# A change to a kernel

A Trainium2 kernel in raw Bass. Each change is traced through the code before it is run; then its result is given, and at the end why.

## The inputs

From the reference program:

~~~python
kernel_name = 'mk_decoder_preln_d1_seqx_r8_33bf95'
~~~

The reference program's inputs, by name, type and shape:

~~~text
x: float32 [16, 56, 256]
ctx_2048: float32 [16, 1500, 256]
L0_attn_W_Q: float32 [16, 256, 128]
L0_attn_W_K: float32 [16, 256, 128]
L0_attn_W_V: float32 [16, 256, 128]
L0_attn_W_O: float32 [16, 128, 256]
L0_attn_b_Q: float32 [16, 128]
L0_attn_b_K: float32 [16, 128]
L0_attn_b_V: float32 [16, 128]
L0_attn_b_O: float32 [256]
L0_xattn_ln_w: float32 [256]
L0_xattn_ln_b: float32 [256]
L0_xattn_wq: float32 [2048, 256]
L0_xattn_wq_scale: float32 []
L0_xattn_q_in_scale: float32 [256]
L0_xattn_wqx: float32 [2048, 256]
L0_xattn_wqx_scale: float32 []
L0_xattn_qx_in_scale: float32 [256]
L0_xattn_wk: float32 [1024, 256]
L0_xattn_wk_scale: float32 []
L0_xattn_k_in_scale: float32 [256]
L0_xattn_wv: float32 [1024, 256]
L0_xattn_wv_scale: float32 []
L0_xattn_v_in_scale: float32 [256]
L0_xattn_w_kv_x: float32 [2048, 256]
L0_xattn_qln_w: float32 [128]
L0_xattn_qln_b: float32 [128]
L0_xattn_kln_w: float32 [128]
L0_xattn_kln_b: float32 [128]
L0_xattn_qxln_w: float32 [128]
L0_xattn_qxln_b: float32 [128]
L0_xattn_kxln_w: float32 [128]
L0_xattn_kxln_b: float32 [128]
L0_xattn_wproj: float32 [256, 4096]
L0_xattn_proj_w_scale: float32 []
L0_xattn_proj_in_scale: float32 []
L0_xattn_proj_smooth: float32 [4096]
L0_ffn_norm_w: float32 [256]
L0_ffn_gate_w: float32 [16, 256]
L0_ffn_gate_b: float32 [16]
L0_ffn_w1: float32 [16, 512, 256]
L0_ffn_b1: float32 [16, 512]
L0_ffn_w2: float32 [16, 256, 256]
L0_ffn_b2: float32 [16, 256]
~~~

## The kernel

This version passes the check below. Parts that the changes do not touch are left out, as marked.

~~~python
from contextlib import ExitStack
import numpy as np
import concourse.bass as bass
from concourse import mybir
F32 = mybir.dt.float32
F32R = mybir.dt.float32r
BF16 = mybir.dt.bfloat16
U16 = mybir.dt.uint16
ALU = mybir.AluOpType
ACT = mybir.ActivationFunctionType
AX_X = mybir.AxisListType.X
B, S, C = 16, 56, 256
SC = 1500
NH, G, D = 16, 8, 128
HPG = NH // G
KC = C // 128
PAIRS = B // 2
T2 = 2 * S
N = B * S
HH = 8
CH = 512
TT_C, NT_C = 125, 12
E, I, TOPK = 16, 256, 4
# ... lines 24 to 28 left out
V_LNW, V_LNB, V_QS, V_KS, V_QXS, V_VS, V_NW = 0, 2, 4, 6, 8, 10, 12
# ... lines 30 to 33 left out
R_BQKV, R_BO, R_GB = 0, 2 * 6 * CH, 2 * 6 * CH + C
NR = R_GB + E
class Phase(ExitStack):
    def __init__(self, nc):
        super().__init__()
        self.nc, self.sems = nc, []
# ... lines 40 to 42 left out
class Signal:
    def __init__(self, nc, ctx, name, per=1, primed=0):
        self.sem = nc.alloc_semaphore(name)
        ctx.sems.append(self.sem)
        self.per, self.primed = per, primed
    def at(self, i, k):
        return i * self.per + (k + self.primed)
class Chain:
    def __init__(self, eng, step):
        self.eng, self.step, self.i, self.n = eng, step, 0, 0
    def round(self, i):
        self.i, self.n = i, 0
    def __call__(self, ins):
        self.n += 1
        ins.then_inc(self.step.sem, 1)
        self.eng.wait_ge(self.step.sem, self.step.at(self.i, self.n))
    def end(self):
        assert self.n == self.step.per, (self.step.sem, self.n)
# ... lines 61 to 66 left out
def normalise_phase(nc, k, mode):
    with Phase(nc) as ctx:
        ctx.callback(ctx.clear)
        def sb(name, shape, dt=F32):
            return ctx.enter_context(nc.sbuf_tensor(f"{mode}_{name}", shape, dt))
# ... lines 72 to 75 left out
        shift = sb("shift", [T2, PAIRS])
# ... lines 77 to 81 left out
        dve_step = Signal(nc, ctx, mode + "_dve_step")
# ... lines 83 to 85 left out
        turned = Signal(nc, ctx, mode + "_turned")
# ... lines 87 to 93 left out
        with nc.Block() as block:
# ... lines 95 to 102 left out
            def _(dve):
                link = Chain(dve, dve_step)
                def norm(r, dst, src, scale_only=False):
# ... lines 106 to 117 left out
                    dve.sem_inc(pow_in.sem, 1)
# ... lines 119 to 128 left out
                if mode == "attn":
                    norm(0, xn, k.x)
                    dve.sem_inc(normed.sem, 1)
# ... lines 132 to 134 left out
                elif mode == "xattn":
                    norm(0, xn, k.x)
                    norm(1, xn, xn)
                    dve.sem_inc(normed.sem, 1)
# ... lines 139 to 142 left out
                    for n in range(4):
                        for c in range(KC):
                            ins = dve.tensor_scalar(y[:, c, :], lnt[:, c, :], rin[:, 2 * n + c:2 * n + c + 1],
                                                    None, ALU.mult)
                        link(ins)
                        link(quantise(dve, link, k.xq[:, n], y[:], work[:], m[:]))
                else:
                    norm(0, k.xh, k.x)
                    norm(1, xn, k.xh, scale_only=True)
                    dve.sem_inc(normed.sem, 1)
            @block.tensor
            def _(pe):
                pe.wait_ge(normed.sem, 1)
                for j in range(4):
                    for p in range(4):
                        pair, c = 4 * (j % 2) + p, j // 2
                        ins = pe.transpose(xt[j][:, p, 0:T2], xn[:, pair, c * 128:(c + 1) * 128],
                                           k.ident[0:T2, 0:T2])
                    ins.then_inc(turned.sem, 1)
            @block.scalar
            def _(act):
                for j in range(4):
                    act.wait_ge(turned.sem, j + 1)
                    c, t0 = j // 2, (j % 2) * 4 * T2
                    src = xt[j][:, :, 0:T2]
                    dst = (lnt if mode == "xattn" else k.xT)[:, c, t0:t0 + 4 * T2].rearrange("p (a b) -> p a b", a=4)
                    if mode == "attn":
                        ins = act.activation(dst, src, ACT.Copy)
                    elif mode == "xattn":
                        ins = act.activation(dst, src, ACT.Identity, scale=k.vec[:, V_LNW + c:V_LNW + c + 1],
                                             bias=k.vec[:, V_LNB + c:V_LNB + c + 1])
# ... lines 174 to 194 stand in the diff
        crossed = [sb(f"crossed{j}", [T2, CH]) for j in range(2)]
        tok = [sb(f"tok{j}", [T2, CH]) for j in range(2)]
        qkT = sb("qkT", [128, 2 * HH, T2])
        v = sb("v", [T2, HH, D])
        sc = [sb(f"sc{j}", [T2, 4, T2]) for j in range(2)]
        ab = [sb(f"ab{j}", [T2, 4, T2]) for j in range(2)]
        sg = [sb(f"sg{j}", [T2, 4, T2]) for j in range(2)]
        mx = sb("mx", [T2, 2, 4])
        sm = sb("sm", [T2, 2, 4])
        aT = [sb(f"aT{j}", [T2, 4, T2]) for j in range(2)]
        zT = sb("zT", [128, HH, T2])
        pj = [bank(f"pj{j}", [T2, CH]) for j in range(2)]
        tp = [bank(f"tp{j}", [128, 4, T2]) for j in range(2)]
# ... lines 208 to 389 stand in the diff
    INS = (V_QS, V_QS, V_KS, V_QXS, V_QXS, V_VS)
    OUTS = (V_SQ, V_SQ, V_SK, V_SQX, V_SQX, V_SV)
    LNW = (V_QLW, V_QLW, V_KLW, V_QXLW, V_QXLW)
    with Phase(nc) as ctx:
        ctx.callback(ctx.clear)
        def sb(name, shape, dt=F32):
            return ctx.enter_context(nc.sbuf_tensor(f"b{hh}_{name}", shape, dt))
        def bank(name, shape):
            return ctx.enter_context(nc.psum_tensor(f"b{hh}_{name}", shape, F32))
        def sig(name, per=1, primed=0):
            return Signal(nc, ctx, f"b{hh}_{name}", per, primed)
        w_raw = sb("w_raw", [128, 2, KC, CH])
        w_mean = sb("w_mean", [128, KC * 4])
        w_hi = sb("w_hi", [128, 6, KC, CH], F32R)
        w_lo = sb("w_lo", [128, 6, KC, CH], F32R)
        xq = sb("xq_pair", [128, 4, KC, T2], F32R)
        sq = [sb(f"sq{j}", [T2, CH]) for j in range(2)]
# ... lines 407 to 409 left out
        tok = [sb(f"tok{j}", [T2, CH]) for j in range(2)]
        qkT = sb("qkT", [128, HH + 4, T2])
        qxT = sb("qxT", [128, HH, T2])
        qxs = sb("qxs", [128, HH, T2])
        qx_hi = sb("qx_hi", [128, HH, T2], F32R)
        qx_lo = sb("qx_lo", [128, HH, T2], F32R)
        qb = sb("qb", [T2, HPG, 4])
        v = sb("v", [T2, 4, D])
        sc = [sb(f"sc{j}", [T2, 4, T2]) for j in range(2)]
        mx = sb("mx", [T2, 2, 4])
        sm = sb("sm", [T2, 2, 4])
        aT = [sb(f"aT{j}", [T2, 4, T2]) for j in range(2)]
# ... lines 422 to 425 left out
        pj = [bank(f"pj{j}", [T2, CH]) for j in range(3)]
        tp = [bank(f"tp{j}", [128, 4, T2]) for j in range(2)]
        ps = [bank(f"ps{j}", [T2, 4, T2]) for j in range(2)]
# ... lines 429 to 431 left out
        w_loaded, w_ready, w_hi_done, w_lo_done = sig("w_loaded"), sig("w_ready"), sig("w_hi_done"), sig("w_lo_done")
# ... lines 433 to 435 left out
        projected = sig("projected", 6, 1)
# ... lines 437 to 439 left out
        tok_done = sig("tok_done", 6, 1)
        turned = sig("turned", NTC + 2, 1)
        turned_read = sig("turned_read", NTC + 2, 1)
# ... lines 443 to 449 left out
        scored = sig("scored", 2, 1)
        masked = sig("masked", 2, 1)
        shifted = sig("shifted", 2)
        exped = sig("exped", 2)
        weighed = sig("weighed", 2)
        mixed = sig("mixed", 2, 1)
        mixed_read = sig("mixed_read", 2, 1)
        cq_done = sig("cq_done", 2)
        cq_stored = sig("cq_stored")
        dve_step = sig("dve_step", 0)
        with nc.Block() as block:
            @block.sync
            def _(sp):
                for c in range(6):
                    if c >= 2:
                        sp.wait_ge(w_lo_done.sem, c - 1)
                    sp.dma_start(w_raw[:, c % 2], k.d_xattn_w[hh, c]).then_inc(w_loaded.sem, 16)
                    sp.wait_ge(w_loaded.sem, 16 * (c + 1))
                sp.sem_inc(qx_stored.sem, 16)
                sp.sem_inc(cq_stored.sem, 16)
                with sp.Fori(0, PAIRS) as i:
                    sp.wait_ge(qx_lo_done.sem, qx_lo_done.at(i, 1))
                    sp.sem_inc(dma_begun.sem, 1)
                    sp.wait_ge(qb_done.sem, qb_done.at(i, 1))
                    sp.sem_inc(dma_begun.sem, 1)
# ... lines 475 to 499 left out
                    def unturn(c):
                        act.wait_ge(turned.sem, turned.at(i, c + 1))
                        if c == 0:
                            act.wait_ge(scored.sem, scored.at(i, 0))
                        if c == 3:
                            act.wait_ge(qb_done.sem, qb_done.at(i, 0))
                        dst = qkT[:, 4 * c:4 * c + 4, :] if c < 3 else qxT[:, 4 * (c - 3):4 * (c - 3) + 4, :]
                        act.activation(dst, tp[c % 2][:], ACT.Identity, scale=k.vec[:, LNW[c]:LNW[c] + 1],
                                       bias=k.vec[:, LNW[c] + 1:LNW[c] + 2]).then_inc(turned_read.sem, 1)
# ... lines 509 to 620 left out
                    def project(c):
                        pe.wait_ge(tok_done.sem, tok_done.at(i, max(c - 2, 0)))
                        for n in range(2 * KC):
                            w = (w_hi, w_lo)[n % 2]
                            ins = pe.matmul(pj[c % 3][:], xq[:, SRC[c], n // 2, :], w[:, c, n // 2, :],
                                            start=n == 0, stop=n == 2 * KC - 1)
                        ins.then_inc(projected.sem, 1)
                    def turn(c):
                        pe.wait_ge(tok_done.sem, tok_done.at(i, c + 1))
                        pe.wait_ge(turned_read.sem, turned_read.at(i, max(c - 1, 0)))
                        for h in range(4):
                            ins = pe.transpose(tp[c % 2][:, h, :], tok[c % 2][:, h * D:(h + 1) * D], k.ident[0:T2, 0:T2])
                        ins.then_inc(turned.sem, 1)
# ... lines 634 to 664 left out
def context_phase(nc, k):
    QN = HPG * S
    NS = G
    DT = 2 * TT_C
    ND = SC // DT
    PER = 4 * ND
# ... lines 671 to 673 left out
    with Phase(nc) as ctx:
        ctx.callback(ctx.clear)
        def sb(name, shape, dt=F32):
            return ctx.enter_context(nc.sbuf_tensor(f"c_{name}", shape, dt))
        def sig(name, per=1):
            return Signal(nc, ctx, f"c_{name}", per)
# ... lines 680 to 721 left out
        w_loaded, w_ready, w_hi_done, w_lo_done = sig("w_loaded"), sig("w_ready"), sig("w_hi_done"), sig("w_lo_done")
# ... lines 723 to 729 left out
        projected, squared, vared, powed = sig("projected", PER), sig("squared", PER), sig("vared", PER), sig("powed", PER)
        kn_done, k_turned = sig("kn_done", PER), sig("k_turned", PER)
        kT_hi_done, kT_lo_done = sig("kT_hi_done", PER), sig("kT_lo_done", PER)
        scored, biased, exped, rsum_done = sig("scored", NS), sig("biased", NS), sig("exped", NS), sig("rsum_done", NS)
        p_turned, PT_hi_done, PT_lo_done = sig("p_turned", 3 * NS), sig("PT_hi_done", 3 * NS), sig("PT_lo_done", 3 * NS)
        mixed = sig("mixed", 3 * NS)
# ... lines 736 to 740 left out
        def wait(eng, signal_of, b, n):
            if not isinstance(b, int) or signal_of.at(b, n) > 0:
                eng.wait_ge(signal_of.sem, signal_of.at(b, n))
        def there(b, m):
            return not isinstance(b, int) or 0 <= NS * b + m < NS * B
        def run(eng, body):
            body(0)
            with eng.Fori(1, B) as b:
                body(b)
            body(B)
# ... lines 751 to 833 left out
                    def exp(m):
                        if not there(b, m):
                            return
                        wait(act, biased, b, m + 1)
                        wait(act, p_turned, b, 3 * (m - 1))
                        act.activation(P[m % 2][:].rearrange("p (a t) -> p a t", a=3), scores, ACT.Exp, scale=SCALE,
                                       bias=ebias[:, m % 2:m % 2 + 1], accum_out=esum[:, m % 4:m % 4 + 1]).then_inc(exped.sem, 1)
# ... lines 841 to 1004 left out
                        def link(ins):
                            made[0] += 1
                            ins.then_inc(q_step.sem, 1)
                            wait(dve, q_step, b, made[0])
# ... lines 1009 to 1060 left out
                    def score(m):
                        if not there(b, m):
                            return
                        g, par = m % NS, (m // 2) % 2
                        if m >= 0 and m % 4 == 0:
                            wait(pe, q_loaded[g // 4], b, 48)
                        wait(pe, kT_lo_done, b, ND * (m // 2) + ND)
                        wait(pe, exped, b, m)
                        for t in range(3):
                            for n, (x, w) in enumerate(((q_hi, kT_hi), (q_hi, kT_lo), (q_lo, kT_hi))):
                                ins = pe.matmul(scores[:, t, :], x[:, HPG * g:HPG * (g + 1), :].rearrange("p a s -> p (a s)"),
                                                w[:, par, m % 2, t * (SC // 3):(t + 1) * (SC // 3)], start=n == 0, stop=n == 2)
                        ins.then_inc(scored.sem, 1)
                    def turn_weights(m, r):
                        if not there(b, m):
                            return
                        wait(pe, exped, b, m + 1)
                        wait(pe, PT_lo_done, b, 3 * m + r)
                        for a in range(4):
                            j = 4 * r + a
                            ins = pe.transpose(pturned[:, a, :], P[m % 2][:, j * TT_C:(j + 1) * TT_C], k.ident[0:QN, 0:QN])
                        ins.then_inc(p_turned.sem, 1)
# ... lines 1083 to 1136 left out
        def sb(name, shape, dt=F32):
            return ctx.enter_context(nc.sbuf_tensor(f"d_{name}", shape, dt))
        def sig(name, per=1, primed=0):
            return Signal(nc, ctx, f"d_{name}", per, primed)
        w_raw = sb("w_raw", [128, 2, 4, C])
        w_hi = sb("w_hi", [128, NT, C], F32R)
        w_lo = sb("w_lo", [128, NT, C], F32R)
# ... lines 1144 to 1146 left out
        po = [ctx.enter_context(nc.psum_tensor(f"d_po{j}", [T2, C], F32)) for j in range(2)]
        w_loaded, w_hi_done, w_lo_done = [sig("w_loaded0"), sig("w_loaded1")], sig("w_hi_done"), sig("w_lo_done")
        cat_loaded = [sig(f"cat_loaded{j}", 48) for j in range(2)]
        cast = sig("cast", 2, 1)
        summed = sig("summed", 2, 1)
# ... lines 1152 to 1209 left out
def gate_phase(nc, k):
    with Phase(nc) as ctx:
        ctx.callback(ctx.clear)
        def sb(name, shape, dt=F32):
            return ctx.enter_context(nc.sbuf_tensor(f"g_{name}", shape, dt))
        def sig(name, per=1, primed=0):
            return Signal(nc, ctx, f"g_{name}", per, primed)
# ... lines 1217 to 1230 left out
        loaded, logits, ranked, exped_in, exped, gated, g_turned, g_copied, biased = (
            sig("loaded"), sig("logits"), sig("ranked"), sig("exped_in"), sig("exped"), sig("gated"),
            sig("g_turned"), sig("g_copied"), sig("biased"))
        dve_step = sig("dve_step")
# ... lines 1235 to 1297 left out
def expert_phase(nc, k):
    TH = 4 * T2
    NI = I // 128
    with Phase(nc) as ctx:
        ctx.callback(ctx.clear)
        def sb(name, shape, dt=F32):
            return ctx.enter_context(nc.sbuf_tensor(f"e_{name}", shape, dt))
        def sig(name, per=1, primed=0):
            return Signal(nc, ctx, f"e_{name}", per, primed)
        x_hi = sb("x_hi", [128, KC, N], F32R)
        x_lo = sb("x_lo", [128, KC, N], F32R)
# ... lines 1309 to 1316 left out
        sg = [sb(f"sg{j}", [128, TH]) for j in range(2)]
# ... lines 1318 to 1322 left out
        py = [ctx.enter_context(nc.psum_tensor(f"e_py{j}", [T2, 2, C], F32)) for j in range(2)]
        x_split, x_done = sig("x_split"), sig("x_done")
        loaded = [sig(f"loaded{j}", 48) for j in range(2)]
        w_hi_done = sig("w_hi_done", 4)
        w_lo_done = sig("w_lo_done", 4, 1)
# ... lines 1328 to 1333 left out
        dve_step = sig("dve_step", 4 * NI * 3)
        mixed = sig("mixed", 4 * 2, 1)
# ... lines 1336 to 1338 left out
        with nc.Block() as block:
# ... lines 1340 to 1393 left out
                    def add_up(u):
                        j, th = u // 2, u % 2
                        for q in range(2):
                            dve.wait_ge(mixed.sem, mixed.at(i, 2 * u + q + 1))
                            for p2 in range(2):
                                p = 4 * th + 2 * q + p2
                                ins = dve.scalar_tensor_tensor(k.x[:, p, :], py[q][:, p2, :],
                                                               k.gates[:, p, bass.ds(2 * i + j, 1)], k.x[:, p, :],
                                                               ALU.mult, ALU.add)
                            ins.then_inc(added.sem, 1)
                            dve.wait_ge(added.sem, added.at(i, 2 * u + q + 1))
# ... lines 1405 to 1426 left out
            def _(pe):
                pe.sem_inc(hidden.sem, 1)
                pe.sem_inc(mixed.sem, 1)
                pe.wait_ge(x_done.sem, 1)
                with pe.Fori(0, E // 2) as i:
                    def hidden_layer(u):
                        j, th = u // 2, u % 2
                        if th == 0:
                            pe.wait_ge(w_lo_done.sem, w_lo_done.at(i, 2 * j + 2))
# ... lines 1436 to 1445 left out
                    def output_layer(u):
                        j = u // 2
                        pe.wait_ge(act_lo_done.sem, act_lo_done.at(i, NI * (u + 1)))
                        for q in range(2):
# ... lines 1450 to 1457 left out
                            ins.then_inc(mixed.sem, 1)
# ... lines 1459 to 1467 left out
def decoder_layer(nc, d, out):
    k = Shared()
    k.d_attn_w, k.d_attn_wo, k.d_xattn_w = d["attn_w"], d["attn_wo"], d["xattn_w"]
# ... lines 1471 to 1478 left out
    with ExitStack() as ctx:
        def sb(name, shape, dt=F32):
            return ctx.enter_context(nc.sbuf_tensor(name, shape, dt))
        k.x = sb("x", [T2, PAIRS, C])
        k.ident = sb("ident", [128, 128])
        k.vec = sb("vec", [128, NV])
        k.rsm = sb("rsm", [128, 2 * NH])
        with ExitStack() as first:
            k.rows = first.enter_context(nc.sbuf_tensor("rows", [128, NR], F32))
            k.cos = first.enter_context(nc.sbuf_tensor("cos", [T2, D], F32))
            k.sin = first.enter_context(nc.sbuf_tensor("sin", [T2, D], F32))
            k.cmask = first.enter_context(nc.sbuf_tensor("cmask", [T2, T2], F32))
            k.xT = first.enter_context(nc.sbuf_tensor("xT_a", [128, KC, N], F32))
            loaded = first.enter_context(nc.semaphore("loaded"))
            smoothed = first.enter_context(nc.semaphore("smoothed"))
            id_zero = first.enter_context(nc.semaphore("id_zero"))
            with nc.Block() as block:
                @block.sync
                def _(sp):
                    sp.dma_start(k.x[:], d["x"].rearrange("(p b) s c -> (b s) p c", b=2)).then_inc(loaded, 16)
                    sp.dma_start(k.vec[:], d["vec"]).then_inc(loaded, 16)
                    sp.dma_start(k.rows[:], d["rows"].to_broadcast([128, NR])).then_inc(loaded, 16)
                    sp.dma_start(k.cos[:], d["cos"]).then_inc(loaded, 16)
                    sp.dma_start(k.sin[:], d["sin"]).then_inc(loaded, 16)
                    sp.dma_start(k.cmask[:], d["cmask"]).then_inc(loaded, 16)
                    sp.wait_ge(loaded, 96)
                @block.gpsimd
                def _(pool):
                    pool.memset(k.ident[:], 0.0).then_inc(id_zero, 1)
                    pool.wait_ge(id_zero, 1)
                    pool.affine_select(out=k.ident[:], in_=k.ident[:], compare_op=ALU.not_equal, fill=1.0, base=0,
                                       pattern=[[-1, 128]], channel_multiplier=1).then_inc(id_zero, 1)
                    pool.wait_ge(id_zero, 2)
                @block.vector
                def _(dve):
                    dve.wait_ge(loaded, 96)
# ... lines 1515 to 1522 stand in the diff
            bm = second.enter_context(nc.semaphore("bmask_loaded"))
            with nc.Block() as block:
                @block.sync
                def _(sp):
                    sp.dma_start(k.bmask[:], d["bmask"]).then_inc(bm, 16)
                    sp.wait_ge(bm, 16)
            xn_phase(nc, k)
            xattn_half(nc, k, 0)
            xattn_half(nc, k, 1)
        with ExitStack() as third:
            k.c_wraw = third.enter_context(nc.sbuf_tensor("c_wraw", [128, KC, G * D], F32))
            context_phase(nc, k)
        project_phase(nc, k)
        with ExitStack() as fourth:
            k.xh = fourth.enter_context(nc.sbuf_tensor("xh", [T2, PAIRS, C], F32))
            k.xT = fourth.enter_context(nc.sbuf_tensor("xT_f", [128, KC, N], F32))
            k.rows = fourth.enter_context(nc.sbuf_tensor("rows_f", [128, NR], F32))
            k.gates = fourth.enter_context(nc.sbuf_tensor("gates", [T2, PAIRS, E], F32))
            rl = fourth.enter_context(nc.semaphore("rows_loaded"))
            with nc.Block() as block:
                @block.sync
                def _(sp):
                    sp.dma_start(k.rows[:, R_GB:R_GB + E], d["rows"][:, R_GB:R_GB + E].to_broadcast([128, E])).then_inc(rl, 16)
# ... lines 1546 to 1551 left out
def _per_head(w):
    return w.reshape(w.shape[0], KC, 128, D).transpose(2, 0, 1, 3)
def _chunk(w, h0):
    return w[:, h0:h0 + 4].transpose(0, 2, 1, 3).reshape(128, KC, CH)
def _rope():
    inv = 1.0 / np.float32(10000.0) ** (np.arange(0, D, 2, dtype=np.float32) / np.float32(D))
    f = (np.arange(S, dtype=np.float32)[:, None] * inv[None, :].astype(np.float32)).astype(np.float32)
    cos, sin = np.cos(f).astype(np.float32), np.sin(f).astype(np.float32)
    cos = np.tile(np.repeat(cos, 2, axis=1), (2, 1))
# ... lines 1561 to 1571 left out
    at = {n[len("L0_attn_"):]: a for n, a in f.items() if n.startswith("L0_attn_")}
# ... lines 1573 to 1592 left out
    rows = np.concatenate([at[n][8 * h:8 * h + 8].reshape(-1) for h in range(2) for n in ("b_Q", "b_K", "b_V")]
                          + [at["b_O"], ff["gate_b"]]).reshape(1, -1)
    cos, sin = _rope()
    cmask, bmask = _masks()
    ctx = f["ctx_2048"]
# ... lines 1598 to 1617 left out
~~~

## The check

Each version is built for the chip and then run in the instruction-level simulator with its race detector on. The run must end, and the outputs must be finite and agree with the reference within bounds. A version can fail by a data race, a semaphore race, a deadlock, NaN or inf, wrong values, a read of memory that it has not written, or a refusal by the build. The simulator fills memory that was never written with NaN and refuses most reads of bytes that still belong to an earlier tile.

## Change 1, to the kernel above

~~~diff
--- before.py
+++ after.py
@@ -174,21 +174,35 @@
                     else:
                         ins = act.mul(dst, src, k.vec[:, V_NW + c:V_NW + c + 1])
                     ins.then_inc(copied.sem, 1)
-def attn_half(nc, k, hh):
+class Steps:
+    def __init__(self, rounds, per_round):
+        self.rounds, self.per_round = rounds, per_round
+    def wait(self, eng, signal_of, i, n):
+        if not isinstance(i, int) or signal_of.at(i, n) > 0:
+            eng.wait_ge(signal_of.sem, signal_of.at(i, n))
+    def there(self, i, m):
+        return not isinstance(i, int) or 0 <= self.per_round * i + m < self.per_round * self.rounds
+    def run(self, eng, body):
+        body(0)
+        with eng.Fori(1, self.rounds) as i:
+            body(i)
+        body(self.rounds)
+def attention_phase(nc, k):
     NTC = 4
+    NCH = 6
+    NST = 2
     with Phase(nc) as ctx:
         ctx.callback(ctx.clear)
         def sb(name, shape, dt=F32):
-            return ctx.enter_context(nc.sbuf_tensor(f"a{hh}_{name}", shape, dt))
+            return ctx.enter_context(nc.sbuf_tensor(f"a_{name}", shape, dt))
         def bank(name, shape):
-            return ctx.enter_context(nc.psum_tensor(f"a{hh}_{name}", shape, F32))
-        def sig(name, per=1, primed=0):
-            return Signal(nc, ctx, f"a{hh}_{name}", per, primed)
-        w_raw = sb("w_raw", [128, 2, KC, CH])
-        w_hi = sb("w_hi", [128, 6, KC, CH], F32R)
-        w_lo = sb("w_lo", [128, 6, KC, CH], F32R)
-        wo = sb("wo", [128, HH, C])
-        bias = k.rows
+            return ctx.enter_context(nc.psum_tensor(f"a_{name}", shape, F32))
+        def sig(name, per_unit=1):
+            return Signal(nc, ctx, f"a_{name}", 2 * per_unit)
+        w_raw = [sb(f"w_raw{j}", [128, KC, CH]) for j in range(NST)]
+        w_hi = sb("w_hi", [128, 2 * NCH, KC, CH], F32R)
+        w_lo = sb("w_lo", [128, 2 * NCH, KC, CH], F32R)
+        wo = sb("wo", [128, NH, C])
         x_hi = sb("x_hi", [128, KC, T2], F32R)
         x_lo = sb("x_lo", [128, KC, T2], F32R)
         biased = [sb(f"biased{j}", [T2, CH]) for j in range(2)]
@@ -208,182 +222,307 @@
         ps = [bank(f"ps{j}", [T2, 4, T2]) for j in range(2)]
         pz = bank("pz", [128, 4, T2])
         po = bank("po", [T2, C])
-        w_loaded, wo_loaded, w_hi_done, w_lo_done = sig("w_loaded"), sig("wo_loaded"), sig("w_hi_done"), sig("w_lo_done")
-        xhi_done, xlo_done = sig("xhi_done"), sig("xlo_done")
-        projected = sig("projected", 6, 1)
-        proj_read = sig("proj_read", 6, 1)
-        bias_done = sig("bias_done", NTC)
-        cross_done = sig("cross_done", NTC)
-        tok_done = sig("tok_done", NTC)
-        turned = sig("turned", NTC + 2, 1)
-        turned_read = sig("turned_read", NTC + 2, 1)
-        scored = sig("scored", 2, 1)
-        masked = sig("masked", 2, 1)
-        signed = sig("signed", 2)
-        shifted = sig("shifted", 2)
-        exped = sig("exped", 2)
-        weighed = sig("weighed", 2)
-        mixed = sig("mixed", 2, 1)
-        mixed_read = sig("mixed_read", 2, 1)
-        summed = sig("summed", 1, 1)
-        summed_read = sig("summed_read", 1, 1)
-        dve_step = sig("dve_step", 10)
+        w_loaded = [sig(f"w_loaded{j}") for j in range(NST)]
+        wo_loaded, w_hi_done = sig("wo_loaded"), sig("w_hi_done")
+        w_lo_done = [sig(f"w_lo_done{j}") for j in range(2)]
+        xhi_done, xlo_done = Signal(nc, ctx, "a_xhi_done"), Signal(nc, ctx, "a_xlo_done")
+        projected, bias_done = sig("projected", NCH), sig("bias_done", NCH)
+        cosined, cross_done, tok_done = sig("cosined", NTC), sig("cross_done", NTC), sig("tok_done", NTC)
+        turned, turned_read = sig("turned", NTC), sig("turned_read", NTC)
+        scored, masked, maxed = sig("scored", 2), sig("masked", 2), sig("maxed", 2)
+        signed, shifted, exped = sig("signed", 2), sig("shifted", 2), sig("exped", 2)
+        sum_step, inverted, weighed = sig("sum_step", 6), sig("inverted", 2), sig("weighed", 2)
+        w_turned, w_turned_read = sig("w_turned", 2), sig("w_turned_read", 2)
+        mixed, mixed_read = sig("mixed", 2), sig("mixed_read", 2)
+        summed, summed_read = sig("summed"), sig("summed_read")
+        pipe = Steps(PAIRS, 2)
+        wait, there = pipe.wait, pipe.there
+        def first(i, m):
+            return isinstance(i, int) and i == 0 and m == 0
         with nc.Block() as block:
             @block.sync
             def _(sp):
-                for c in range(6):
-                    if c >= 2:
-                        sp.wait_ge(w_lo_done.sem, c - 1)
-                    sp.dma_start(w_raw[:, c % 2], k.d_attn_w[hh, c]).then_inc(w_loaded.sem, 16)
-                    if c == 0:
-                        sp.dma_start(wo[:], k.d_attn_wo[:, hh * HH:(hh + 1) * HH, :]).then_inc(wo_loaded.sem, 16)
-                    sp.wait_ge(w_loaded.sem, 16 * (c + 1))
+                for c in range(2 * NCH):
+                    if c >= NST:
+                        old = c - NST
+                        sp.wait_ge(w_lo_done[old // NCH].sem, old % NCH + 1)
+                    sp.dma_start(w_raw[c % NST][:], k.d_attn_w[c // NCH, c % NCH]).then_inc(w_loaded[c % NST].sem, 16)
+                    if c == 2 * NCH - 1:
+                        sp.dma_start(wo[:], k.d_attn_wo).then_inc(wo_loaded.sem, 16)
+                sp.wait_ge(wo_loaded.sem, 16)
+            def weight_hi(act, c):
+                act.wait_ge(w_loaded[c % NST].sem, 16 * (c // NST + 1))
+                act.activation(w_hi[:, c], w_raw[c % NST][:], ACT.Copy).then_inc(w_hi_done.sem, 1)
+            def weight_lo(eng, c):
+                eng.wait_ge(w_hi_done.sem, c + 1)
+                eng.tensor_tensor(w_lo[:, c], w_raw[c % NST][:], w_hi[:, c].bitcast(F32),
+                                  ALU.subtract).then_inc(w_lo_done[c // NCH].sem, 1)
             @block.scalar
             def _(act):
-                for c in range(6):
-                    act.wait_ge(w_loaded.sem, 16 * (c + 1))
-                    act.activation(w_hi[:, c], w_raw[:, c % 2], ACT.Copy).then_inc(w_hi_done.sem, 1)
-                act.sem_inc(turned_read.sem, 1)
-                act.sem_inc(mixed_read.sem, 1)
-                with act.Fori(0, PAIRS) as i:
-                    act.wait_ge(projected.sem, projected.at(i, 0))
-                    act.activation(x_hi[:], k.xT[:, :, bass.ds(i * T2, T2)], ACT.Copy).then_inc(xhi_done.sem, 1)
-                    act.wait_ge(scored.sem, scored.at(i, 0))
-                    for c in range(NTC):
-                        act.wait_ge(turned.sem, turned.at(i, c + 1))
-                        act.activation(qkT[:, 4 * c:4 * c + 4, :], tp[c % 2][:], ACT.Copy).then_inc(turned_read.sem, 1)
-                    for s in range(2):
-                        act.wait_ge(masked.sem, masked.at(i, s + 1))
+                for c in range(NCH):
+                    weight_hi(act, c)
+                def body(i):
+                    def absolute(m, s):
+                        if not there(i, m):
+                            return
+                        wait(act, maxed, i, 2 * m + s + 1)
                         act.activation(ab[s][:], sc[s][:], ACT.Abs)
                         act.activation(sg[s][:], sc[s][:], ACT.Sign).then_inc(signed.sem, 1)
-                    for s in range(2):
-                        act.wait_ge(shifted.sem, shifted.at(i, s + 1))
+                    def exp(m, s):
+                        if not there(i, m):
+                            return
+                        wait(act, shifted, i, 2 * m + s + 1)
                         act.activation(ab[s][:], ab[s][:], ACT.Exp).then_inc(exped.sem, 1)
-                    for s in range(2):
-                        act.wait_ge(turned.sem, turned.at(i, NTC + s + 1))
-                        act.activation(aT[s][:], tp[s][0:T2], ACT.Copy).then_inc(turned_read.sem, 1)
+                    def unturn(m, c):
+                        if not there(i, m):
+                            return
+                        if c == 0:
+                            wait(act, scored, i, 2 * m)
+                        wait(act, turned, i, NTC * m + c + 1)
+                        act.activation(qkT[:, 4 * c:4 * c + 4, :], tp[c // 3][:], ACT.Copy).then_inc(turned_read.sem, 1)
+                        if first(i, m):
+                            weight_hi(act, NCH + c)
+                    def unturn_weights(m, s):
+                        if not there(i, m):
+                            return
+                        wait(act, w_turned, i, 2 * m + s + 1)
+                        act.activation(aT[s][:], tp[1][0:T2], ACT.Copy).then_inc(w_turned_read.sem, 1)
+                    def head_outputs(m, s):
+                        if not there(i, m):
+                            return
                         if s == 0:
-                            act.wait_ge(summed.sem, summed.at(i, 0))
-                        act.wait_ge(mixed.sem, mixed.at(i, s + 1))
+                            wait(act, summed, i, m)
+                        wait(act, mixed, i, 2 * m + s + 1)
                         act.activation(zT[:, 4 * s:4 * s + 4, :], pz[:], ACT.Copy).then_inc(mixed_read.sem, 1)
+                    for m in range(2):
+                        if m == 0 and there(i, 0):
+                            wait(act, projected, i, 0)
+                            act.activation(x_hi[:], k.xT[:, :, bass.ds(i * T2, T2)], ACT.Copy).then_inc(xhi_done.sem, 1)
+                        absolute(m - 1, 0)
+                        absolute(m - 1, 1)
+                        exp(m - 1, 0)
+                        unturn(m, 0)
+                        exp(m - 1, 1)
+                        unturn_weights(m - 1, 0)
+                        unturn(m, 1)
+                        unturn_weights(m - 1, 1)
+                        unturn(m, 2)
+                        head_outputs(m - 1, 0)
+                        unturn(m, 3)
+                        head_outputs(m - 1, 1)
+                        if first(i, m):
+                            for c in range(NTC, NCH):
+                                weight_hi(act, NCH + c)
+                pipe.run(act, body)
             @block.gpsimd
             def _(pool):
-                for c in range(6):
-                    pool.wait_ge(w_hi_done.sem, c + 1)
-                    pool.tensor_tensor(w_lo[:, c], w_raw[:, c % 2], w_hi[:, c].bitcast(F32),
-                                       ALU.subtract).then_inc(w_lo_done.sem, 1)
-                with pool.Fori(0, PAIRS) as i:
-                    pool.wait_ge(xhi_done.sem, xhi_done.at(i, 1))
-                    pool.tensor_tensor(x_lo[:], k.xT[:, :, bass.ds(i * T2, T2)], x_hi[:].bitcast(F32),
-                                       ALU.subtract).then_inc(xlo_done.sem, 1)
-                    for c in range(NTC):
-                        pool.wait_ge(bias_done.sem, bias_done.at(i, c + 1))
+                def body(i):
+                    def cross(m, c):
+                        if not there(i, m):
+                            return
+                        wait(pool, bias_done, i, NCH * m + c + 1)
+                        wait(pool, tok_done, i, NTC * m + c - 1)
                         src = biased[c % 2][:].rearrange("p (h e two) -> p h e two", h=4, two=2)
                         dst = crossed[c % 2][:].rearrange("p (h e two) -> p h e two", h=4, two=2)
                         sin = k.sin[:, 0:D // 2].unsqueeze(1).to_broadcast([T2, 4, D // 2])
                         nsin = k.sin[:, D // 2:D].unsqueeze(1).to_broadcast([T2, 4, D // 2])
                         pool.tensor_tensor(dst[:, :, :, 0], src[:, :, :, 1], nsin, ALU.mult)
                         pool.tensor_tensor(dst[:, :, :, 1], src[:, :, :, 0], sin, ALU.mult).then_inc(cross_done.sem, 1)
+                        if first(i, m):
+                            weight_lo(pool, NCH + c)
+                    def weigh(m, s):
+                        if not there(i, m):
+                            return
+                        wait(pool, inverted, i, 2 * m + s + 1)
+                        pool.tensor_tensor(sc[s][:], sc[s][:], sm[:, s, :].unsqueeze(2).to_broadcast([T2, 4, T2]),
+                                           ALU.mult).then_inc(weighed.sem, 1)
+                    for m in range(2):
+                        if m == 0 and there(i, 0):
+                            wait(pool, xhi_done, i, 1)
+                            pool.tensor_tensor(x_lo[:], k.xT[:, :, bass.ds(i * T2, T2)], x_hi[:].bitcast(F32),
+                                               ALU.subtract).then_inc(xlo_done.sem, 1)
+                        cross(m, 0)
+                        cross(m, 1)
+                        weigh(m - 1, 0)
+                        cross(m, 2)
+                        weigh(m - 1, 1)
+                        cross(m, 3)
+                        if first(i, m):
+                            for c in range(NTC, NCH):
+                                weight_lo(pool, NCH + c)
+                pipe.run(pool, body)
             @block.vector
             def _(dve):
-                link = Chain(dve, dve_step)
-                for s in (proj_read, masked, summed_read):
-                    dve.sem_inc(s.sem, 1)
-                with dve.Fori(0, PAIRS) as i:
-                    link.round(i)
-                    def add_bias(c):
-                        dve.wait_ge(projected.sem, projected.at(i, c + 1))
-                        out = biased[c % 2][:] if c < NTC else v[:, 4 * (c - NTC):4 * (c - NTC) + 4, :].rearrange("p h e -> p (h e)")
-                        if c == NTC:
-                            dve.wait_ge(mixed.sem, mixed.at(i, 0))
-                        at = R_BQKV + (hh * 6 + c) * CH
-                        return dve.tensor_tensor(out, pj[c % 2][:], bias[0:T2, at:at + CH], ALU.add)
-                    for c in range(NTC):
-                        ins = add_bias(c)
-                        ins.then_inc(bias_done.sem, 1)
-                        dve.wait_ge(bias_done.sem, bias_done.at(i, c + 1))
-                        dve.wait_ge(turned.sem, turned.at(i, max(c - 1, 0)))
+                for c in range(NCH):
+                    weight_lo(dve, c)
+                def body(i):
+                    def add_bias(m, c, out):
+                        wait(dve, projected, i, NCH * m + c + 1)
+                        at = R_BQKV + (m * NCH + c) * CH
+                        dve.tensor_tensor(out, pj[c % 2][:], k.rows[0:T2, at:at + CH], ALU.add).then_inc(bias_done.sem, 1)
+                    def rotate(m, c):
+                        if not there(i, m):
+                            return
+                        add_bias(m, c, biased[c % 2][:])
+                        wait(dve, bias_done, i, NCH * m + c + 1)
+                        wait(dve, turned, i, NTC * m + c - 1)
                         cos = k.cos[:, :].unsqueeze(1).to_broadcast([T2, 4, D])
-                        t3 = tok[c % 2][:].rearrange("p (h e) -> p h e", h=4)
-                        dve.tensor_tensor(t3, biased[c % 2][:].rearrange("p (h e) -> p h e", h=4), cos,
-                                          ALU.mult).then_inc(proj_read.sem, 1)
-                        dve.wait_ge(proj_read.sem, proj_read.at(i, c + 1))
-                        dve.wait_ge(cross_done.sem, cross_done.at(i, c + 1))
+                        dve.tensor_tensor(tok[c % 2][:].rearrange("p (h e) -> p h e", h=4),
+                                          biased[c % 2][:].rearrange("p (h e) -> p h e", h=4), cos,
+                                          ALU.mult).then_inc(cosined.sem, 1)
+                    def rotated(m, c):
+                        if not there(i, m):
+                            return
+                        wait(dve, cosined, i, NTC * m + c + 1)
+                        wait(dve, cross_done, i, NTC * m + c + 1)
                         dve.tensor_tensor(tok[c % 2][:], tok[c % 2][:], crossed[c % 2][:], ALU.add).then_inc(tok_done.sem, 1)
-                    for c in range(NTC, 6):
-                        add_bias(c).then_inc(proj_read.sem, 1)
-                    for s in range(2):
-                        dve.wait_ge(scored.sem, scored.at(i, s + 1))
-                        link(dve.tensor_tensor(sc[s][:], ps[s][:],
-                                               k.cmask[:, :].unsqueeze(1).to_broadcast([T2, 4, T2]), ALU.mult))
+                    def values(m, s):
+                        if not there(i, m):
+                            return
+                        wait(dve, mixed, i, 2 * (m - 1) + s + 1)
+                        add_bias(m, NTC + s, v[:, 4 * s:4 * s + 4, :].rearrange("p h e -> p (h e)"))
+                    def mask(m, s):
+                        if not there(i, m):
+                            return
+                        wait(dve, scored, i, 2 * m + s + 1)
+                        wait(dve, w_turned, i, 2 * (m - 1) + s + 1)
+                        dve.tensor_tensor(sc[s][:], ps[s][:], k.cmask[:, :].unsqueeze(1).to_broadcast([T2, 4, T2]),
+                                          ALU.mult).then_inc(masked.sem, 1)
+                        wait(dve, masked, i, 2 * m + s + 1)
                         dve.tensor_reduce(mx[:, s, :], sc[s][:], AX_X, ALU.max,
-                                          apply_absolute_value=True).then_inc(masked.sem, 1)
-                    for s in range(2):
-                        dve.wait_ge(signed.sem, signed.at(i, s + 1))
-                        dve.wait_ge(masked.sem, masked.at(i, s + 1))
+                                          apply_absolute_value=True).then_inc(maxed.sem, 1)
+                    def shift(m, s):
+                        if not there(i, m):
+                            return
+                        wait(dve, signed, i, 2 * m + s + 1)
+                        wait(dve, maxed, i, 2 * m + s + 1)
                         dve.tensor_tensor(ab[s][:], ab[s][:], mx[:, s, :].unsqueeze(2).to_broadcast([T2, 4, T2]),
                                           ALU.subtract).then_inc(shifted.sem, 1)
-                    for s in range(2):
-                        dve.wait_ge(exped.sem, exped.at(i, s + 1))
-                        link(dve.tensor_tensor(sc[s][:], ab[s][:], sg[s][:], ALU.mult))
-                        link(dve.tensor_reduce(sm[:, s, :], sc[s][:], AX_X, ALU.add, apply_absolute_value=True))
-                        link(dve.tensor_scalar(sm[:, s, :], sm[:, s, :], 1e-6, None, ALU.add))
-                        link(dve.reciprocal(sm[:, s, :], sm[:, s, :]))
-                        dve.tensor_tensor(sc[s][:], sc[s][:], sm[:, s, :].unsqueeze(2).to_broadcast([T2, 4, T2]),
-                                          ALU.mult).then_inc(weighed.sem, 1)
-                    dve.wait_ge(summed.sem, summed.at(i, 1))
-                    xp = k.x[:, bass.ds(i, 1), :].rearrange("p a c -> p (a c)")
-                    dve.tensor_tensor(xp, po[:], xp, ALU.add).then_inc(summed_read.sem, 1)
-                    link.end()
+                    def row_sums(m, s):
+                        if not there(i, m):
+                            return
+                        wait(dve, exped, i, 2 * m + s + 1)
+                        n = 6 * m + 3 * s
+                        dve.tensor_tensor(sc[s][:], ab[s][:], sg[s][:], ALU.mult).then_inc(sum_step.sem, 1)
+                        wait(dve, sum_step, i, n + 1)
+                        dve.tensor_reduce(sm[:, s, :], sc[s][:], AX_X, ALU.add,
+                                          apply_absolute_value=True).then_inc(sum_step.sem, 1)
+                        wait(dve, sum_step, i, n + 2)
+                        dve.tensor_scalar(sm[:, s, :], sm[:, s, :], 1e-6, None, ALU.add).then_inc(sum_step.sem, 1)
+                        wait(dve, sum_step, i, n + 3)
+                        dve.reciprocal(sm[:, s, :], sm[:, s, :]).then_inc(inverted.sem, 1)
+                    def add_up(m):
+                        if not there(i, m):
+                            return
+                        pair = i - 1 if m < 0 else i
+                        wait(dve, summed, i, m + 1)
+                        wait(dve, summed_read, i, m)
+                        xp = k.x[:, bass.ds(pair, 1), :].rearrange("p a c -> p (a c)")
+                        dve.tensor_tensor(xp, po[:], xp, ALU.add).then_inc(summed_read.sem, 1)
+                    for m in range(2):
+                        mask(m - 1, 0)
+                        mask(m - 1, 1)
+                        rotate(m, 0)
+                        shift(m - 1, 0)
+                        rotate(m, 1)
+                        shift(m - 1, 1)
+                        rotated(m, 0)
+                        row_sums(m - 1, 0)
+                        add_up(m - 2)
+                        rotate(m, 2)
+                        rotated(m, 1)
+                        row_sums(m - 1, 1)
+                        rotate(m, 3)
+                        rotated(m, 2)
+                        rotated(m, 3)
+                        values(m, 0)
+                        values(m, 1)
+                pipe.run(dve, body)
             @block.tensor
             def _(pe):
-                for s in (projected, turned, scored, mixed, summed):
-                    pe.sem_inc(s.sem, 1)
-                pe.wait_ge(w_lo_done.sem, 6)
-                pe.wait_ge(wo_loaded.sem, 16)
-                with pe.Fori(0, PAIRS) as i:
-                    pe.wait_ge(xlo_done.sem, xlo_done.at(i, 1))
-                    def project(c):
-                        pe.wait_ge(proj_read.sem, proj_read.at(i, max(c - 1, 0)))
+                def body(i):
+                    def project(m, c):
+                        if not there(i, m):
+                            return
+                        if isinstance(i, int) and i == 0:
+                            pe.wait_ge(w_lo_done[m].sem, c + 1)
+                        if m == 0 and c == 0:
+                            wait(pe, xlo_done, i, 1)
+                        wait(pe, bias_done, i, NCH * m + c - 1)
                         terms = [(x, w, kc) for kc in range(KC) for x, w in ((x_hi, w_hi), (x_hi, w_lo), (x_lo, w_hi))]
                         for n, (x, w, kc) in enumerate(terms):
-                            ins = pe.matmul(pj[c % 2][:], x[:, kc, :], w[:, c, kc, :], start=n == 0,
+                            ins = pe.matmul(pj[c % 2][:], x[:, kc, :], w[:, NCH * m + c, kc, :], start=n == 0,
                                             stop=n == len(terms) - 1)
                         ins.then_inc(projected.sem, 1)
-                    def turn(c):
-                        pe.wait_ge(tok_done.sem, tok_done.at(i, c + 1))
-                        pe.wait_ge(turned_read.sem, turned_read.at(i, max(c - 1, 0)))
+                    def turn(m, c):
+                        if not there(i, m):
+                            return
+                        wait(pe, tok_done, i, NTC * m + c + 1)
+                        if c < 3:
+                            wait(pe, turned_read, i, NTC * m + (c if c else -1))
+                        else:
+                            wait(pe, turned_read, i, NTC * m)
+                            wait(pe, w_turned_read, i, 2 * m)
                         for h in range(4):
-                            ins = pe.transpose(tp[c % 2][:, h, :], tok[c % 2][:, h * D:(h + 1) * D], k.ident[0:T2, 0:T2])
+                            ins = pe.transpose(tp[c // 3][:, h, :], tok[c % 2][:, h * D:(h + 1) * D], k.ident[0:T2, 0:T2])
                         ins.then_inc(turned.sem, 1)
-                    for c in range(6):
-                        project(c)
-                        if 1 <= c <= NTC:
-                            turn(c - 1)
-                    for s in range(2):
-                        pe.wait_ge(turned_read.sem, turned_read.at(i, NTC))
-                        pe.wait_ge(masked.sem, masked.at(i, 0))
+                    def turn_weights(m, s):
+                        if not there(i, m):
+                            return
+                        wait(pe, weighed, i, 2 * m + s + 1)
+                        if s == 0:
+                            wait(pe, turned_read, i, NTC * (m + 1))
+                        wait(pe, w_turned_read, i, 2 * m + s)
                         for h in range(4):
-                            ins = pe.matmul(ps[s][:, h, :], qkT[:, 4 * s + h, :], qkT[:, HH + 4 * s + h, :],
-                                            start=True, stop=True)
-                        ins.then_inc(scored.sem, 1)
-                    for s in range(2):
-                        pe.wait_ge(weighed.sem, weighed.at(i, s + 1))
-                        for h in range(4):
-                            ins = pe.transpose(tp[s][0:T2, h, :], sc[s][:, h, :], k.ident[0:T2, 0:T2])
-                        ins.then_inc(turned.sem, 1)
-                    for s in range(2):
-                        pe.wait_ge(turned_read.sem, turned_read.at(i, NTC + s + 1))
-                        pe.wait_ge(proj_read.sem, proj_read.at(i, 6))
-                        pe.wait_ge(mixed_read.sem, mixed_read.at(i, s))
+                            ins = pe.transpose(tp[1][0:T2, h, :], sc[s][:, h, :], k.ident[0:T2, 0:T2])
+                        ins.then_inc(w_turned.sem, 1)
+                    def mix(m, s):
+                        if not there(i, m):
+                            return
+                        wait(pe, w_turned_read, i, 2 * m + s + 1)
+                        wait(pe, bias_done, i, NCH * (m + 1) if s else NCH * m + NTC + 1)
+                        wait(pe, mixed_read, i, 2 * m + s)
                         for h in range(4):
                             ins = pe.matmul(pz[:, h, :], v[:, 4 * s + h, :], aT[s][:, h, :], start=True, stop=True)
                         ins.then_inc(mixed.sem, 1)
-                    pe.wait_ge(mixed_read.sem, mixed_read.at(i, 2))
-                    pe.wait_ge(summed_read.sem, summed_read.at(i, 0))
-                    for h in range(HH):
-                        ins = pe.matmul(po[:], zT[:, h, :], wo[:, h, :], start=h == 0, stop=h == HH - 1)
-                    ins.then_inc(summed.sem, 1)
+                    def sum_heads(m):
+                        if not there(i, m):
+                            return
+                        if isinstance(i, int) and 2 * i + m == 0:
+                            pe.wait_ge(wo_loaded.sem, 16)
+                        wait(pe, mixed_read, i, 2 * m + 2)
+                        wait(pe, summed_read, i, m)
+                        for h in range(HH):
+                            ins = pe.matmul(po[:], zT[:, h, :], wo[:, m % 2 * HH + h, :], start=h == 0, stop=h == HH - 1)
+                        ins.then_inc(summed.sem, 1)
+                    def score(m):
+                        if not there(i, m):
+                            return
+                        wait(pe, turned_read, i, NTC * (m + 1))
+                        for s in range(2):
+                            wait(pe, masked, i, 2 * (m - 1) + s + 1)
+                            for h in range(4):
+                                ins = pe.matmul(ps[s][:, h, :], qkT[:, 4 * s + h, :], qkT[:, HH + 4 * s + h, :],
+                                                start=True, stop=True)
+                            ins.then_inc(scored.sem, 1)
+                    for m in range(2):
+                        sum_heads(m - 2)
+                        project(m, 0)
+                        project(m, 1)
+                        project(m, 2)
+                        turn(m, 0)
+                        project(m, 3)
+                        turn_weights(m - 1, 0)
+                        turn(m, 1)
+                        project(m, 4)
+                        turn_weights(m - 1, 1)
+                        turn(m, 2)
+                        mix(m - 1, 0)
+                        project(m, 5)
+                        turn(m, 3)
+                        mix(m - 1, 1)
+                        score(m)
+                pipe.run(pe, body)
 def xattn_half(nc, k, hh):
     NTC = 5
     SRC = (0, 0, 1, 2, 2, 3)
@@ -1515,8 +1654,7 @@
                     dve.reciprocal(k.rsm[:], k.vec[:, V_SM:V_SM + 2 * NH]).then_inc(smoothed, 1)
                     dve.wait_ge(smoothed, 1)
             normalise_phase(nc, k, "attn")
-            attn_half(nc, k, 0)
-            attn_half(nc, k, 1)
+            attention_phase(nc, k)
         with ExitStack() as second:
             k.xq = second.enter_context(nc.sbuf_tensor("xq", [128, 4, KC, N], BF16))
             k.bmask = second.enter_context(nc.sbuf_tensor("bmask", [T2, T2], F32))
~~~

### Trace

1. Hunks in order.
 - `Steps` adds `wait`, `there` and `run`: `body(0)`, `Fori(1, 8)`, `body(8)`.
 - Two `attn_half` calls become one `attention_phase`. `w_hi`/`w_lo` grow to 12 chunks, `wo` to 16 heads, and `w_raw` becomes two tensors.
 - Signals lose priming, and `sig` doubles the `per` it is given.
 - SP loads 12 chunks and `wo`. Weight splitting moves to ACT plus DVE (0 to 5) and Pool (6 to 11).
 - ACT, Pool, DVE and PE become pipelined bodies over 16 units. `tp[0]` serves turns 0 to 2; `tp[1]` serves turn 3 and the weights.
 - The caller makes one call.

2. Space. Growth is 49152 + 8192 = 57344 bytes, so the total needs adding.
 - Phase: `w_raw` 8192, `w_hi` and `w_lo` 98304, `wo` 16384, `x_hi`/`x_lo` 1792, `biased`/`crossed`/`tok` 12288, `qkT` 7168, `v` 4096, `sc`/`ab`/`sg` 10752, `mx`/`sm` 64, `aT` 3584, `zT` 3584. Sum 166208.
 - Outside: `x` 8192, `ident` 512, `rsm` 128, `rows` 25664, `cos` and `sin` 1024, `cmask` 448, `xT_a` 7168. Sum 43136.
 - Total 209344 plus `vec`, whose NV is left out. The Trainium skill's SBUF page gives about 208 KiB usable, so about 3,500 bytes remain for `vec` and alignment. A vector of some tens of columns fits.
 - PSUM: 2+2+2+1+1 = 8 banks.

3. Weight staging. Can `w_raw[0]` be overwritten early? For c=2, SP waits `w_lo_done[0] >= 1`, and that DVE op waited on `w_hi_done >= 1`, so both readers are done. For c=6, `w_lo_done[0] >= 5`; for c=8, `w_lo_done[1] >= 1` from Pool; for c=11, `>= 4`. ACT waits for 16, 16, 32, 32, up to 96 on two separate semaphores, with one DMA outstanding on each. Sound.

4. Start-up cycle? Pool `weight_lo(6)` needs `weight_hi(6)`, placed after ACT `unturn(0,0)`. That needs `turn(0,0)`, hence `tok_done` 1, hence `cross_done` 1, which Pool issues before `weight_lo(6)`. Next, `cross(0,1)` follows, and feeds `turn(0,1)`, `unturn(0,1)`, `weight_hi(7)`. The same holds to c=9; 10 and 11 follow `unturn(0,3)`. PE's `project(1,c)` waits on `w_lo_done[1] >= c+1`, which Pool reaches without unit 1. No cycle.

5. Projection ring. `project(m,c)` waits for `bias_done` 6m+c-1, which covers the reader of chunk c-2: c=2 needs 1, and unit 1 c=0 needs 5. `x_hi` waits for `projected` 12i, after every earlier read. `xlo_done` has per 1 and value i+1. Sound.

6. Rotation buffers. `rotate(m,2)` rewrites `biased[0]` after `rotated(m,0)` waited on `cross_done` 4m+1. `crossed[0]` at c=2 waits for `tok_done` 4m+1. `tok[0]` at c=2 waits for `turned` 4m+1. All name the previous user.

7. `tp` banks. Turn 0 waits for `turned_read` 4m-1, the previous unit's c=2 read; turns 1 and 2 wait for 4m+1 and 4m+2. Turn 3 waits for 4m and `w_turned_read` 2m. `turn_weights(m,0)` waits for 4(m+1), and s=1 for `w_turned_read` 2m+1. Each bank is drained first.

8. Softmax buffers. `mask` waits for `w_turned` 2(m-1)+s+1, freeing `sc[s]` and, behind it, `sm`. `sum_step` grows by 3 per half: n=0, 3 in unit 0 and 6, 9 in unit 1, 12 per round. `score` waits for `masked` of the previous unit. `mix` reads `v` after `bias_done` 6m+5 or 6m+6, and `values` waits for the matching `mixed`. `head_outputs` waits for `summed`. These agree.

9. Middle-trip cycle? In unit m, PE's `turn_weights(m-1,0)` needs DVE `row_sums(m-1,0)`, placed after `rotated(m,0)`, which needs only `project(m,0)` and `project(m,1)`, issued before. `turn(m,2)` needs `rotate(m,3)`, which needs `project(m,3)` and `turn(m,1)`, both earlier. At `body(8)` only units 14 and 15 remain; the last `add_up(-1)` waits for `summed` 16 and uses pair 7. It ends.

10. Who orders the write of `wo` before `sum_heads` reads it? SP issues the DMA after chunk 11's, with `wo_loaded` +16, and itself waits. PE's wait is guarded by `if isinstance(i, int) and 2 * i + m == 0`. The calls are `sum_heads(m - 2)`, so the argument is -2 or -1.
 - `body(0)`: `there(0,-2)` and `there(0,-1)` are false; it returns before the guard.
 - `Fori` body: `there` is true for a register, and i=1 with -2 is unit 0. But i is not an int, so no wait is emitted.
 - `body(8)`: i is an int, 16-2=14 and 16-1=15, neither zero.
 The wait on `wo_loaded` is therefore never emitted on PE. The removed `pe.wait_ge(wo_loaded.sem, 16)` had been the only PE wait on it.

11. Does another chain order it? The waits of `sum_heads` are `mixed_read` and `summed_read`, from ACT and DVE; neither engine waits on `wo_loaded` or on anything SP does after it. The `w_lo_done[1]` chain reaches chunk 11's own `w_loaded[1]` only. The Trainium skill's DMA page says DMAs through the same engine are unordered and that only the full completion semaphore shows data landed, so chunk 11's completion proves nothing about `wo`. SP's final wait only holds SP and the end of the block.

12. What would be seen? The 2 MiB transfer starts around unit 0's end, and the first `po` matmul comes after unit 1's projections and much further work, so bytes have probably landed by then; unwritten reads and NaN are less likely than the report of unordered accesses. The missing ordering is independent of schedule: PE matmuls reading `wo[:, 0:8]` against the DMA write. The other places close, so the forecast is a data race on `wo`, reported at the first `sum_heads` in loop trip i=1.

Verdict before the run: it fails with a data race (chance of passing: 4 in 100).

### Result

The version failed with a data race.

~~~text
RaceCondition: Single-core race (core 0)
READ(a_wo) without proper synchronization with prior op WRITE(a_wo) that updates a_wo_loaded to 16, but this READ only waited on a_wo_loaded >= 0 since its last clear or decrement (1 increments before that are not counted). The prior op is SDMA packets on HWDGE queue of SP (qSPDynamicHW) engines 0,1,2,3,4,5,6,7,8,9,10,11,12,13,14,15 (#18 on engine 0).
Prior Instruction I-220 :  SP DMACopy out=[dt.float32@a_wo_set:[[4096, 128], [1, 4096]]] in=[dt.float32@attn_wo_dram_set:[[4096, 128], [1, 4096]]] queue=qSPDynamicHW mode=Copy oob_is_err=True cce_op=AluOpType.bypass single_packet=False ant_dge_precooked=True  update:S[a_wo_loaded]+=16
Current Instruction I-1152 :  PE Matmult wait:S[a_summed_read]>=R[PE_tmp_1149] out=[dt.float32@a_po_set:[[256, 112], [1, 256]]] in=[dt.float32@a_wo_set:[[4096, 128], [1, 256]], dt.float32@a_zT_set:[[896, 128], [1, 112]]] start_tensor_calc=True stop_tensor_calc=False tile_size=(128, 128) tile_position=(0, 0) 
~~~

## Trying a fix

Step 10 found this fault: the READ of `a_wo` by the PE Matmult into `a_po` (I-1152) has waited only for `a_wo_loaded >= 0`, while the SP DMACopy (I-220) raises it to 16. The repair tried here emits that wait where `sum_heads` really runs; no other printed guard has this slip.

~~~diff
--- before.py
+++ after.py
@@ -489,6 +489,5 @@
                         if not there(i, m):
                             return
-                        if isinstance(i, int) and 2 * i + m == 0:
-                            pe.wait_ge(wo_loaded.sem, 16)
+                        pe.wait_ge(wo_loaded.sem, 16)
                         wait(pe, mixed_read, i, 2 * m + 2)
                         wait(pe, summed_read, i, m)
~~~

Every `sum_heads` that passes `there` now waits for the full 16, starting in trip i=1, and the count stays there for later trips. Nothing new is allocated. SP's path to the `wo` load needs only Pool's split of chunk 9, reached within unit 0, so no cycle forms. The remaining risk is a second race in the attention pipeline that this report hid; the buffer counts were recounted and agree. Chance of passing: 90 in 100.

The patched version passed the check.

The run confirms that the missing wait was the one fault the check could see; the patched version was not run on a chip. The patch cures the fault, since PE now waits for the full 16 before any matmul reads `wo`. It gives up no part of the pipeline. The wait is repeated for all 16 units, where the first would do; a single wait at the end of PE's `body(0)` is another place.

## Why change 1 failed

The deciding rule, from the message, is that a read needs proper synchronization with the prior write, such as a wait, direct or through a chain, for that write's full increment. A guard evaluated at build time decides whether such a wait exists at all. Before the change, `pe.wait_ge(wo_loaded.sem, 16)` stood unguarded before the PE loop, so every `wo` read followed it.

The Trainium skill's DMA page says only the full 16 shows that all data landed, so a chip could multiply by stale `wo` bytes. Whether its timing would hide that is not run.

The trace in hindsight. The forecast before the run was right. Step 10 decided it by evaluating the guard for `body(0)`, the register loop and `body(8)`; step 11 excluded an indirect chain. The recount gives 209344 bytes before `vec`, 8 banks, and `summed` 16 with pair 7 at the end. Step 2 rested on the left-out NV. Step 12's view that the bytes have "probably landed" was a guess about timing; the result shows a race report but measures no arrival. The patched version keeps the rest of the phase, so in the simulator its space, start-up order and rings hold.

To carry over. When a loop is peeled and units are shifted back by the pipeline, evaluate each build-time guard around a one-time wait for the first peeled body, the register trips and the last body. Here the first unit's `sum_heads` fell in a register trip, where `isinstance(i, int)` removed the wait.
